# A change to a kernel

A Trainium2 kernel in raw Bass. Each change is traced through the code before it is run; then its result is given, and at the end why.

## The inputs

The reference program's inputs, by name, type and shape:

~~~text
x: float32 [64, 128, 256]
ctx_1024: float32 [64, 128, 256]
mask_BxSxS2_ff1: float32 [64, 128, 128]
g_xattn: float32 [1]
g_ffn: float32 [1]
L0_xattn_Wq: float32 [256, 256]
L0_xattn_bq: float32 [256]
L0_xattn_Wk: float32 [256, 256]
L0_xattn_bk: float32 [256]
L0_xattn_Wv: float32 [256, 256]
L0_xattn_bv: float32 [256]
L0_xattn_Wo: float32 [256, 256]
L0_xattn_bo: float32 [256]
L0_ffn_gate_w: float32 [8, 256]
L0_ffn_w_gate: float32 [8, 1024, 256]
L0_ffn_w_up: float32 [8, 1024, 256]
L0_ffn_w_down: float32 [8, 256, 1024]
~~~

## The kernel

This version passes the check below. Parts that the changes do not touch are left out, as marked.

~~~python
from contextlib import ExitStack
import concourse.bass as bass
from concourse import mybir
F32 = mybir.dt.float32
F32R = mybir.dt.float32r
F16 = mybir.dt.float16
BF16 = mybir.dt.bfloat16
ALU = mybir.AluOpType
ACT = mybir.ActivationFunctionType
AXX = mybir.AxisListType.X
B, S, D = 64, 128, 256
H, DH = 16, 16
E, FF, K = 8, 1024, 32
P = 128
DC = D // P
FC = FF // P
GB = 4
G = B // GB
T = GB * S
HU = 4
UB = H // HU
U = GB * UB
HC = P // DH
VP = 3 * DH
# ... lines 25 to 30 left out
class Chain:
    def __init__(self, eng, sem, base=0):
        self.eng, self.sem, self.base, self.n = eng, sem, base, 0
    def mark(self, ins):
        self.n += 1
        ins.then_inc(self.sem, 1)
    def settle(self):
        self.eng.wait_ge(self.sem, self.base + self.n)
    def link(self, ins):
        self.mark(ins)
        self.settle()
class Room:
    def __init__(self, nc, ctx, tag):
        self.nc, self.ctx, self.tag = nc, ctx, tag
    def sb(self, name, shape, dt):
        return self.ctx.enter_context(self.nc.sbuf_tensor(f"{self.tag}_{name}", shape, dt))
    def ps(self, name, shape, dt):
        return self.ctx.enter_context(self.nc.psum_tensor(f"{self.tag}_{name}", shape, dt))
    def sem(self, name):
        return self.ctx.enter_context(self.nc.semaphore(f"{self.tag}_{name}"))
def raw(ap):
    return ap.bitcast(F32)
def constants(nc, keep, a):
    c = {
        "id32": keep.sb("id32", [P, P], F32),
        "id16": keep.sb("id16", [P, P], F16),
# ... lines 57 to 63 left out
    with ExitStack() as ctx:
# ... lines 65 to 69 left out
        def _(sp):
# ... lines 71 to 73 left out
        def _(act):
# ... lines 75 to 77 left out
        def _(pool):
            chain = Chain(pool, pool_link)
# ... lines 80 to 85 left out
            for name in ("id32", "id16", "idb"):
                chain.mark(nc.gpsimd.affine_select(out=c[name][:], in_=c[name][:], compare_op=ALU.not_equal, fill=1.0,
                                                   base=0, pattern=[[-1, P]], channel_multiplier=1))
            for half in range(DC):
                v = c["own"][:, half, :, :]
                for sign, base in ((1, K * EC * half), (-1, K - 1 - K * EC * half)):
                    chain.link(nc.gpsimd.affine_select(out=v, in_=v, compare_op=ALU.is_ge, fill=0.0, base=base,
# ... lines 93 to 99 stand in the diff
        WN = ("q", "k", "v", "o")
        wraw = r.sb("wraw", [P, DC, D], F32)
        whi = {n: r.sb(f"w{n}hi", [P, DC, D], F32R) for n in WN}
        wlo = {n: r.sb(f"w{n}lo", [P, DC, D], F32R) for n in WN}
        gateT = r.sb("gateT", [P, DC, E], F32)
        bqk = r.sb("bqk", [P, 2, DC], F32)
        bvo = r.sb("bvo", [P, 2, D], F32)
        minus_half = r.sb("minus_half", [P, GB], F32)
        after = r.sb("after", [P, 4], F32)
        eps = r.sb("eps", [P, GB], F32)
        x_in = r.sb("x_in", [P, GB, D], F32)
        x_res = r.sb("x_res", [P, GB, D], F32)
# ... lines 112 to 118 stand in the diff
        rstd = r.sb("rstd", [P, 2, GB], F32)
        xn = r.sb("xn", [P, GB, D], F32)
        xnhi = r.sb("xnhi", [P, DC, T], F32R)
        xnlo = r.sb("xnlo", [P, DC, T], F32R)
        qhi = r.sb("qhi", [P, 2, DC, T], F32R)
        qlo = r.sb("qlo", [P, 2, DC, T], F32R)
        kk = r.sb("kk", [P, 2, DC, T], F32R)
        kb = [r.sb(f"kb{i}", [P, 2, DC, HC, 2 * S], F32R) for i in range(2)]
        v32 = r.sb("v32", [P, 2, D], F32)
        vr = r.sb("vr", [P, 2, D], F32)
# ... lines 129 to 137 stand in the diff
        on = r.sb("on", [P, 2, GB, D], F32)
# ... lines 139 to 145 stand in the diff
        lsum = r.sb("lsum", [P, GB], F32)
        score_ps = [r.ps(f"score{i}", [P, HU, S], F32) for i in range(2)]
        pT_ps = [r.ps(f"pT_ps{i}", [P, 2, HU, S], F16) for i in range(2)]
        o_ps = [r.ps(f"o_ps{i}", [P, 512], F32) for i in range(2)]
        m_ps = [r.ps(f"m_ps{i}", [P, 512], F32) for i in range(2)]
        w_loaded, w_split, w_link = r.sem("w_loaded"), r.sem("w_split"), r.sem("w_link")
        w_hi = r.sem("w_hi")
        const_loaded, bias_ready = r.sem("const_loaded"), r.sem("bias_ready")
# ... lines 154 to 166 stand in the diff
        pT_out = [r.sem("pT_out_even"), r.sem("pT_out_odd")]
        o_read, on_ready = r.sem("o_read"), r.sem("on_ready")
        oT_full, ohi_ready, o_split = r.sem("oT_full"), r.sem("ohi_ready"), r.sem("o_split")
        wo_full, x2_ready, stats2_ready, rstd2_ready, xln_ready = (
            r.sem(n) for n in ("wo_full", "x2_ready", "stats2_ready", "rstd2_ready", "xln_ready"))
        xres_biased = r.sem("xres_biased")
        xlnT_full, xlnT_out, lg_full, lg_out, lgx_ready, aff_ready = (
            r.sem(n) for n in ("xlnT_full", "xlnT_out", "lg_full", "lg_out", "lgx_ready", "aff_ready"))
        x2_stored, xln_stored = r.sem("x2_stored"), r.sem("xln_stored")
        x_v = a["x"].rearrange("(g b) p d -> g p b d", b=GB)
        y_v = a["ctxT"].rearrange("(c p) (g t) -> g p c t", p=P, t=T)
        mask_v = a["mask"].rearrange("(g b) q k -> g q b k", b=GB)
# ... lines 179 to 195 stand in the diff
            for n, name in enumerate(WN):
                if n:
                    sp.wait_ge(w_split, n)
                sp.dma_start(wraw[:], a[f"w{name}T"].rearrange("(c p) n -> p c n", p=P)).then_inc(w_loaded, 16)
            sp.dma_start(gateT[:], a["gateT"].rearrange("(c p) n -> p c n", p=P)).then_inc(const_loaded, 16)
            with nc.allow_non_contiguous_dma(reason="bias columns, once"):
                sp.dma_start(bqk[:, 0, :], a["bq"].rearrange("(c p) -> p c", p=P)).then_inc(const_loaded, 16)
# ... lines 203 to 235 stand in the diff
            sp.wait_ge(xln_stored, 16 * G)
        @block.gpsimd
        def _(pool):
# ... lines 239 to 242 left out
            pool.wait_ge(rstd_link, 1)
            pool.wait_ge(bias_ready, 1)
            def rsqrt(n, ready, done, base):
# ... lines 246 to 273 stand in the diff
            pe.wait_ge(w_split, 4)
            pe.wait_ge(const_loaded, 80)
            def three(out, whi_, wlo_, xhi_, xlo_, first, last):
# ... lines 277 to 285 stand in the diff
                    pair, t = b // 2, slice((b % 2) * S, (b % 2 + 1) * S)
                    u = (g - 1) * U + s
                    if s == 0:
                        pe.wait_ge(q_split, g * 2)
                    if s % (U // 2) == 0:
                        pe.wait_ge(k_spread[pair], g * 16 * 2 * HC)
                    if not isinstance(g, int) or g > 1 or s >= 2:
                        pe.wait_ge(negs_ready, u - 1)
                    q1 = qhi[:, old, ch, b * S:(b + 1) * S]
                    q2 = qlo[:, old, ch, b * S:(b + 1) * S]
# ... lines 296 to 339 stand in the diff
                                                           on[:, par, b, ch * P:(ch + 1) * P], c["id32"][:])
                            last.then_inc(oT_full, 1)
                    if has_c and C_WO <= s < C_WO + GB:
                        b = s - C_WO
                        if b == 0:
                            pe.wait_ge(o_split, (g - 1) * 2)
                        t = slice(b * S, (b + 1) * S)
# ... lines 347 to 349 left out
                        if b % 2:
                            last.then_inc(wo_full, 1)
                    if has_c and s == C_LNT:
                        pe.wait_ge(xln_ready, g - 1)
# ... lines 354 to 358 left out
                    if has_c and s == C_LG:
                        pe.wait_ge(xlnT_out, (g - 1) * 2)
                        for b in range(GB):
                            for ch in range(DC):
                                last = nc.tensor.matmul(m_ps[0][:, b * E:(b + 1) * E], xlnT[:, ch, b * S:(b + 1) * S],
                                                        gateT[:, ch, :], start=(ch == 0), stop=(ch == DC - 1))
# ... lines 365 to 375 stand in the diff
                                                           xn[:, b, ch * P:(ch + 1) * P], c["id32"][:])
                            last.then_inc(xnT_full, 1)
                    if has_a and s in (A_Q, A_K):
                        name, hi, lo, full = ("q", xnhi, xnlo, q_full) if s == A_Q else ("k", yhi, ylo, k_full)
                        if s == A_Q:
                            pe.wait_ge(xn_split, (g + 1) * 2)
                        else:
                            pe.wait_ge(y_split, (g + 1) * 2)
                            pe.wait_ge(yhi_ready, g + 1)
# ... lines 385 to 391 left out
                    if has_a and A_V <= s < A_V + GB:
                        b = s - A_V
                        if b == 0:
                            pe.wait_ge(k_split, (g + 1) * 2)
# ... lines 396 to 399 left out
                        if b % 2:
                            last.then_inc(v_full, 1)
            steps(pe, step)
        @block.scalar
        def _(act):
            for n, name in enumerate(WN):
# ... lines 406 to 444 stand in the diff
                        nc.scalar.activation(lgx[:], lg[:], ACT.Exp).then_inc(lg_out, 1)
# ... lines 446 to 459 stand in the diff
                        for ch in range(DC):
                            act.wait_ge(k_full, g * 2 + ch + 1)
                            if not isinstance(g, int) or g > 0:
                                for pair in range(2):
# ... lines 464 to 469 stand in the diff
            for n, name in enumerate(WN):
                dve.wait_ge(w_hi, n + 1)
                nc.vector.scalar_tensor_tensor(out=wlo[name][:], in0=wraw[:], scalar=-0.25 if name == "q" else 1.0,
                                               in1=whi[name][:], op0=ALU.mult, op1=ALU.subtract).then_inc(w_split, 1)
            dve.wait_ge(const_loaded, 80)
            nc.vector.tensor_scalar(bvo[:, 1, :], bvo[:, 1, :], c["tg"][:, 0:1], None, ALU.mult).then_inc(w_link, 1)
            nc.vector.tensor_scalar(bqk[:, 0, :], bqk[:, 0, :], -0.25, None, ALU.mult).then_inc(w_link, 1)
            dve.wait_ge(w_link, 2)
            nc.vector.tensor_copy(after[:, 0:2], bqk[:, 0, :]).then_inc(bias_ready, 1)
            def norm(x_tile, out, n, chain, ready, rstd_done, count, done):
                for b in range(GB):
                    chain.mark(nc.vector.bn_stats(stats[:, n, b, :], x_tile[:, b, :]))
                chain.settle()
                nc.vector.tensor_copy(after[:, 2 + n:3 + n], stats[:, n, 0, 0:1])
                for b in range(GB):
                    last = nc.vector.bn_aggr(mv[:, n, b, :], stats[:, n, b, :])
                last.then_inc(ready, 1)
            def normalise(x_tile, out, n, rstd_done, count, done):
                dve.wait_ge(rstd_done, count)
                for b in range(GB):
# ... lines 490 to 517 stand in the diff
                            last = nc.vector.tensor_tensor_reduce(
# ... lines 519 to 552 stand in the diff
                            nc.vector.tensor_tensor(olo[:, ch, :], m_ps[ch][:], ohi[:, ch, :], ALU.subtract).then_inc(o_split, 1)
                    if has_c and s in (C_WO + 1, C_WO + 3):
                        n = (s - C_WO) // 2
# ... lines 556 to 562 stand in the diff
                            in1=x_res[:, 2 * n:2 * n + 2, :], op0=ALU.mult, op1=ALU.add).then_inc(x2_ready, 1)
                    if has_c and s == C_WO + 3:
                        dve.wait_ge(x2_ready, (g - 1) * 2)
                        norm(x2, xln, 1, Chain(dve, ln2_link, (g - 2) * GB), stats2_ready, None, None, None)
                    if has_c and s == C_WO + 4:
                        if not isinstance(g, int) or g > 2:
                            dve.wait_ge(xln_stored, (g - 2) * 16)
                            dve.wait_ge(xlnT_full, (g - 2) * 2)
                        normalise(x2, xln, 1, rstd2_ready, g - 1, xln_ready)
                    if has_c and s == C_LG:
                        chain = Chain(dve, soft_link, (g - 2) * 5)
                        dve.wait_ge(lg_full, g - 1)
                        l3 = m_ps[0][:, 0:GB * E].rearrange("p (b e) -> p b e", e=E)
                        chain.link(nc.vector.tensor_reduce(lmax[:], l3, AXX, ALU.max))
                        nc.vector.tensor_tensor(lg[:], l3, lmax[:].unsqueeze(2).to_broadcast([P, GB, E]),
                                                ALU.subtract).then_inc(lgx_ready, 1)
                        dve.wait_ge(lg_out, g - 1)
# ... lines 580 to 584 left out
                    if has_a and s == A_XT:
                        for ch in range(DC):
                            dve.wait_ge(xnhi_ready, g * 2 + ch + 1)
                            nc.vector.tensor_tensor(xnlo[:, ch, :], m_ps[ch][:], xnhi[:, ch, :], ALU.subtract).then_inc(xn_split, 1)
                    if has_a and s == A_Q:
                        for ch in range(DC):
                            dve.wait_ge(qhi_ready, g * 2 + ch + 1)
                            nc.vector.scalar_tensor_tensor(out=qlo[:, par, ch, :], in0=m_ps[ch][:], scalar=bqk[:, 0, ch:ch + 1],
                                                           in1=qhi[:, par, ch, :], op0=ALU.add, op1=ALU.subtract).then_inc(q_split, 1)
                    if has_a and s == A_K:
                        for ch in range(DC):
                            dve.wait_ge(khi_ready, g * 2 + ch + 1)
                            nc.vector.scalar_tensor_tensor(out=kk[:, 1, ch, :], in0=m_ps[ch][:], scalar=bqk[:, 1, ch:ch + 1],
# ... lines 598 to 613 stand in the diff
        r = Room(nc, ctx, "g")
        work = r.sb("work", [P, RT, S], F32)
        top = r.sb("top", [P, RT, 8], F32)
        sel = r.sb("sel", [P, RT, S], F32)
        ones = r.sb("ones", [P, S], F32)
        rank = r.sb("rank", [P, RT, S], F32)
# ... lines 620 to 635 left out
        link, tr_full, pos_full, pos_out, aff_split = (r.sem(n) for n in ("link", "tr_full", "pos_full", "pos_out", "aff_split"))
        rank_ready = r.sem("rank_ready")
        x_loaded = [r.sem("x_loaded0"), r.sem("x_loaded1")]
# ... lines 639 to 642 left out
        xln_v = xln_dram.rearrange("(g b) p d -> g p b d", b=GB)
# ... lines 644 to 653 left out
        def _(sp):
            def load(g, par):
                sp.dma_start(xg[:, par], xln_v[g]).then_inc(x_loaded[par], 16)
            load(0, 0)
            load(1, 1)
            def step(g, par):
                sp.wait_ge(ghi_ready, (g + 1) * 4)
                sp.wait_ge(glo_ready, (g + 1) * 4)
                for x, t in ((0, ghi), (1, glo)):
                    for ch in range(DC):
                        dst = rows_dram[x, ch, g].rearrange("e p n -> p e n")
                        sp.dma_start(dst, raw(t[:, par, ch]).rearrange("p e b k -> p e (b k)")).then_inc(stored[par], 16)
# ... lines 666 to 678 left out
        def _(pe):
# ... lines 680 to 686 left out
            def step(g, par):
                pe.wait_ge(hot_ready, g + 1)
                pe.wait_ge(xlo_ready, g + 1)
                for ch in range(DC):
                    for n in range(2):
                        bank = x_ps[ch * 2 + n]
# ... lines 693 to 718 left out
        def _(act):
            def step(g, par):
                act.wait_ge(x_loaded[par], (g - par) * 8 + 16)
                if not isinstance(g, int) or g > 0:
                    act.wait_ge(x_full, g * 4)
                nc.scalar.activation(xhi[:], xg[:, par], ACT.Copy).then_inc(xhi_ready, 1)
                act.wait_ge(hot_ready, g + 1)
                if not isinstance(g, int) or g > 0:
                    act.wait_ge(g_full, g)
                nc.scalar.activation(hotb[:], hot[:, par].bitcast(F32), ACT.Copy).then_inc(hotb_ready, 1)
                for ch in range(DC):
                    for n in range(2):
                        act.wait_ge(x_full, g * 4 + ch * 2 + n + 1)
                        if later(g) and ch == 0 and n == 0:
                            act.wait_ge(stored[par], (g - par) * 32)
                        nc.scalar.activation(ghi[:, par, ch, :, 2 * n:2 * n + 2, :].rearrange("p e b k -> p b e k"),
                                             x_ps[ch * 2 + n][:], ACT.Copy).then_inc(ghi_ready, 1)
                act.wait_ge(hT_full, g + 1)
                nc.scalar.activation(c["onehotT"][:, bass.ds(g * GB, GB)], hT_ps[:], ACT.Copy).then_inc(hT_out, 1)
            pairs(act, step)
        @block.gpsimd
        def _(pool):
            def step(g, par):
                pool.wait_ge(xhi_ready, g + 1)
                nc.gpsimd.tensor_tensor(xlo[:], xg[:, par], xhi[:], ALU.subtract).then_inc(xlo_ready, 1)
            pairs(pool, step)
        @block.vector
        def _(dve):
            chain = Chain(dve, link)
# ... lines 748 to 795 left out
def experts(nc, c, a, rows_dram, out_dram):
    with ExitStack() as ctx:
# ... lines 798 to 808 left out
        yT = r.sb("yT", [P, DC, 512], F32)
# ... lines 810 to 814 left out
        w_loaded, w_hi, w_split = r.sem("w_loaded"), r.sem("w_hi"), r.sem("w_split")
        x_loaded = [r.sem("x_loaded0"), r.sem("x_loaded1")]
# ... lines 817 to 835 left out
        def _(sp):
# ... lines 837 to 877 left out
        def _(pe):
# ... lines 879 to 925 left out
        def _(act):
# ... lines 927 to 957 left out
        def _(dve):
# ... lines 959 to 997 left out
def combine(nc, c, a, x2_dram, rows_out_dram, y_dram):
    CB = 2
    with ExitStack() as ctx:
# ... lines 1001 to 1015 left out
        x2_v = x2_dram.rearrange("(n b) p d -> n p b d", b=CB)
        y_v = y_dram.rearrange("(n b) p d -> n p b d", b=CB)
# ... lines 1018 to 1029 left out
            def step(n, par):
                if later(n, 1):
                    sp.wait_ge(lo_ready, n - 1)
                    sp.wait_ge(y_ready, n - 1)
                sp.dma_start(rows[:, par], rows_v[n]).then_inc(loaded[par], 16)
                sp.dma_start(xres[:, par], x2_v[n]).then_inc(res_loaded[par], 16)
# ... lines 1036 to 1038 left out
            def step(n, par):
                if later(n, 1):
                    pool.wait_ge(full, n - 1)
                nc.gpsimd.tensor_copy(hot[:, par], c["onehotT"][:, bass.ds(n * CB, CB)]).then_inc(hot_ready, 1)
# ... lines 1043 to 1045 left out
            def step(n, par):
                act.wait_ge(gate_ready, n + 1)
                act.wait_ge(loaded[par], (n - par) * 8 + 16)
                if later(n, 1):
                    act.wait_ge(full, n - 1)
                for b in range(CB):
                    for h in range(DC):
                        last = nc.scalar.activation(rhi[:, par, b, h, :], rows[:, par, b, h, :], ACT.Copy,
                                                    scale=gate[:, par, b, h:h + 1])
                last.then_inc(hi_ready, 1)
                act.wait_ge(y_ready, n + 1)
                act.dma_start(y_v[n], y[:, par]).then_inc(stored[par], 16)
# ... lines 1058 to 1062 left out
            def step(n, par):
                pe.wait_ge(hot_ready, n + 1)
                pe.wait_ge(lo_ready, n + 1)
                if later(n, 1):
                    pe.wait_ge(y_ready, n - 1)
                for b in range(CB):
                    for h in range(DC):
                        for part, x in enumerate((rhi, rlo)):
                            last = nc.tensor.matmul(ps[par][:, b, :], hot[:, par, b, h, :], x[:, par, b, h, :],
                                                    start=(h == 0 and part == 0), stop=(h == DC - 1 and part == 1))
                last.then_inc(full, 1)
# ... lines 1074 to 1095 left out
def program(nc, a, y_dram):
    x2_dram = nc.dram_tensor("x2_scratch", [B, S, D], F32, kind="Internal").ap()
    xln_dram = nc.dram_tensor("xln_scratch", [B, S, D], F32, kind="Internal").ap()
# ... lines 1099 to 1128 left out
~~~

## The check

Each version is built for the chip and then run in the instruction-level simulator with its race detector on. The run must end, and the outputs must be finite and agree with the reference within bounds. A version can fail by a data race, a semaphore race, a deadlock, NaN or inf, wrong values, a read of memory that it has not written, or a refusal by the build. The simulator fills memory that was never written with NaN and refuses most reads of bytes that still belong to an earlier tile.

## Change 1, to the kernel above

~~~diff
--- before.py
+++ after.py
@@ -93,7 +93,7 @@
                                                        pattern=[[0, 3], [-sign * K, E]], channel_multiplier=sign))
             chain.settle()
     return c
-LT, LP = 3, 4
+LE, LH, LO, LT, LP, LD = 0, 2, 2, 4, 5, 6
 def attention(nc, c, a, x2_dram, xln_dram):
     with ExitStack() as ctx:
         r = Room(nc, ctx, "a")
@@ -112,7 +112,7 @@
         yT = r.sb("yT", [P, DC, T], F32)
         yhi = r.sb("yhi", [P, DC, T], F32R)
         ylo = r.sb("ylo", [P, DC, T], F32R)
-        mask = r.sb("mask", [P, GB, S], F32)
+        mask = wraw[:].rearrange("p c n -> p (c n)").rearrange("p (b q) -> p b q", b=GB)
         far = r.sb("far", [P, 2, GB, S], F32)
         stats = r.sb("stats", [P, 2, GB, 6], F32)
         mv = r.sb("mv", [P, 2, GB, 2], F32)
@@ -129,9 +129,9 @@
         v3 = r.sb("v3", [P, 2, GB, H, 3, DH], BF16)
         negs = r.sb("negs", [P, 2, HU, S], F32)
         negmax = r.sb("negmax", [P, 2, HU], F32)
-        prob = r.sb("prob", [P, 2, HU, S], F32)
-        sums = r.sb("sums", [P, 2, H], F32)
-        rinv = r.sb("rinv", [P, H], F32)
+        prob = r.sb("prob", [P, 4, HU, S], F32)
+        sums = r.sb("sums", [P, GB, H], F32)
+        rinv = r.sb("rinv", [P, 2, H], F32)
         phl = r.sb("phl", [P, 4, 2, HU, S], F16)
         pT = r.sb("pT", [P, 2, 2, HU, S], F16)
         osum = r.sb("osum", [P, 2, H // 2, DH], F32)
@@ -139,7 +139,7 @@
         ohi, olo = xnhi, xnlo
         x2 = r.sb("x2", [P, GB, D], F32)
         xln = r.sb("xln", [P, GB, D], F32)
-        xlnT = r.sb("xlnT", [P, DC, T], F32)
+        xlnT = x_in[:].rearrange("p b d -> p (b d)").rearrange("p (c t) -> p c t", c=DC)
         lg = r.sb("lg", [P, GB, E], F32)
         lgx = r.sb("lgx", [P, GB, E], F32)
         lmax = r.sb("lmax", [P, GB], F32)
@@ -154,13 +154,14 @@
         kb_zero = r.sem("kb_zero")
         x_loaded, y_loaded, mask_loaded, xres_loaded = (r.sem(n) for n in ("x_loaded", "y_loaded", "mask_loaded", "xres_loaded"))
         y_split, yhi_ready = r.sem("y_split"), r.sem("yhi_ready")
-        ln_link, ln2_link, v_link, soft_link, on_link = (r.sem(n) for n in ("ln_link", "ln2_link", "v_link", "soft_link", "on_link"))
+        ln_link, ln2_link, soft_link, on_link = (r.sem(n) for n in ("ln_link", "ln2_link", "soft_link", "on_link"))
         stats_ready, rstd_ready, xn_ready, rstd_link = (r.sem(n) for n in ("stats_ready", "rstd_ready", "xn_ready", "rstd_link"))
         xnT_full, xnhi_ready, xn_split = r.sem("xnT_full"), r.sem("xnhi_ready"), r.sem("xn_split")
         q_full, qhi_ready, q_split = r.sem("q_full"), r.sem("qhi_ready"), r.sem("q_split")
         k_full, khi_ready, k_split = r.sem("k_full"), r.sem("khi_ready"), r.sem("k_split")
         k_spread = [r.sem("k_spread0"), r.sem("k_spread1")]
         v_full, v_ready, far_ready = r.sem("v_full"), r.sem("v_ready"), r.sem("far_ready")
+        v32_ready, v1_ready, vr_ready, v2_ready = (r.sem(n) for n in ("v32_ready", "v1_ready", "vr_ready", "v2_ready"))
         score_full, negs_ready, prob_ready = r.sem("score_full"), r.sem("negs_ready"), r.sem("prob_ready")
         phi_ready, plo_ready = r.sem("phi_ready"), r.sem("plo_ready")
         pT_full, pv_done = r.sem("pT_full"), r.sem("pv_done")
@@ -179,17 +180,32 @@
         x2_v = x2_dram.rearrange("(g b) p d -> g p b d", b=GB)
         xln_v = xln_dram.rearrange("(g b) p d -> g p b d", b=GB)
         def steps(eng, step):
-            step(0, 0, True, False, False)
-            step(1, 1, True, True, False)
-            with eng.Fori(1, G // 2) as i:
-                step(i * 2, 0, True, True, True)
-                step(i * 2 + 1, 1, True, True, True)
-            step(G, 0, False, True, True)
-            step(G + 1, 1, False, False, True)
-        C_OT, C_WO, C_LNT, C_LG = 0, 2, 7, 9
-        C_RSTD = 5
-        A_XT, A_Q, A_K, A_V = 10, 12, 13, 14
-        SLOT = U + LP
+            step(-1, 1, False, False, False, True)
+            step(0, 0, True, False, False, True)
+            step(1, 1, True, True, False, True)
+            step(2, 0, True, True, True, True)
+            step(3, 1, True, True, True, True)
+            with eng.Fori(2, G // 2 - 1) as i:
+                step(i * 2, 0, True, True, True, True)
+                step(i * 2 + 1, 1, True, True, True, True)
+            step(G - 2, 0, True, True, True, True)
+            step(G - 1, 1, True, True, True, False)
+            step(G, 0, False, True, True, False)
+            step(G + 1, 1, False, False, True, False)
+        def by_head(t):
+            return t[:].rearrange("p b (h d) -> p (b h) d", d=DH)
+        def v_parts(par, n):
+            return [v3[:, par, 2 * n:2 * n + 2, :, i, :].rearrange("p b h d -> p (b h) d") for i in range(3)]
+        def lagging(g, s, lag, has_b, has_c):
+            if s >= lag:
+                return (s - lag, 1, (g - 1) * U + s - lag) if has_b else None
+            return (s - lag + U, 2, (g - 2) * U + s - lag + U) if has_c else None
+        def early(n, first):
+            return isinstance(n, int) and n < first
+        A_XT, A_Q, A_K, A_V = 0, 1, 3, 4
+        C_OT, C_WO, C_LNT, C_LG = 8, 9, 14, 15
+        C_RSTD = 13
+        L_STATS, L_Y, L_XN, A_FAR = 7, 8, 10, 3
         block = ctx.enter_context(nc.Block())
         @block.sync
         def _(sp):
@@ -203,33 +219,41 @@
                 sp.dma_start(bqk[:, 1, :], a["bk"].rearrange("(c p) -> p c", p=P)).then_inc(const_loaded, 16)
             sp.dma_start(bvo[:, 0, :], a["bv"].partition_broadcast(P)).then_inc(const_loaded, 16)
             sp.dma_start(bvo[:, 1, :], a["bo"].partition_broadcast(P)).then_inc(const_loaded, 16)
-            def step(g, par, has_a, has_b, has_c):
+            def step(g, par, has_a, has_b, has_c, has_l):
+                if has_l:
+                    if not early(g, 0):
+                        if not early(g, 3):
+                            sp.wait_ge(lg_full, g - 2)
+                        sp.wait_ge(y_split, (g + 1) * 2)
+                        sp.wait_ge(xn_ready, g + 1)
+                    sp.dma_start(x_in[:], x_v[g + 1]).then_inc(x_loaded, 16)
+                    sp.dma_start(yT[:], y_v[g + 1]).then_inc(y_loaded, 16)
                 if has_a:
-                    if not isinstance(g, int) or g > 0:
-                        sp.wait_ge(y_split, g * 2)
-                        sp.wait_ge(xn_ready, g)
+                    if not early(g, 1):
                         sp.wait_ge(far_ready, g)
-                    sp.dma_start(x_in[:], x_v[g]).then_inc(x_loaded, 16)
-                    sp.dma_start(yT[:], y_v[g]).then_inc(y_loaded, 16)
-                    sp.dma_start(mask[:], mask_v[g]).then_inc(mask_loaded, 16)
+                    else:
+                        sp.wait_ge(w_split, 4)
+                    sp.dma_start(mask, mask_v[g]).then_inc(mask_loaded, 16)
                 if has_c:
-                    if not isinstance(g, int) or g > 2:
+                    if not early(g, 3):
                         sp.wait_ge(x2_ready, (g - 2) * 2)
                     sp.dma_start(x_res[:], x_v[g - 2]).then_inc(xres_loaded, 16)
-                    sp.wait_ge(x2_ready, (g - 1) * 2)
-                    sp.dma_start(x2_v[g - 2], x2[:]).then_inc(x2_stored, 16)
-                    sp.wait_ge(xln_ready, g - 1)
-                    sp.dma_start(xln_v[g - 2], xln[:]).then_inc(xln_stored, 16)
-                if has_a:
-                    sp.wait_ge(k_split, (g + 1) * 2)
-                    for pair in range(2):
-                        if not isinstance(g, int) or g > 0:
+                for pair in range(2):
+                    if has_a:
+                        sp.wait_ge(k_split, (g + 1) * 2)
+                        if not early(g, 1):
                             sp.wait_ge(score_full, g * U - U // 2 + pair * U // 2)
                         for h in range(HC):
                             for x in range(2):
                                 sp.dma_start(raw(kb[pair][h * DH:(h + 1) * DH, x, :, h, :]),
                                              raw(kk[h * DH:(h + 1) * DH, x, :, pair * 2 * S:(pair + 1) * 2 * S])
                                              ).then_inc(k_spread[pair], 16)
+                    if has_c and pair == 0:
+                        sp.wait_ge(x2_ready, (g - 1) * 2)
+                        sp.dma_start(x2_v[g - 2], x2[:]).then_inc(x2_stored, 16)
+                if has_c:
+                    sp.wait_ge(xln_ready, g - 1)
+                    sp.dma_start(xln_v[g - 2], xln[:]).then_inc(xln_stored, 16)
             sp.wait_ge(kb_zero, 2)
             steps(sp, step)
             sp.wait_ge(x2_stored, 16 * G)
@@ -246,28 +270,35 @@
                 nc.gpsimd.tensor_tensor(rstd[:, n, :], mv[:, n, :, 1], eps[:], ALU.add).then_inc(rstd_link, 1)
                 pool.wait_ge(rstd_link, base)
                 nc.gpsimd.tensor_tensor(rstd[:, n, :], rstd[:, n, :], minus_half[:], ALU.pow).then_inc(done, 1)
-            def step(g, par, has_a, has_b, has_c):
-                if has_a:
-                    pool.wait_ge(stats_ready, g + 1)
-                    first = g if isinstance(g, int) and g < 2 else g + (g - 2)
-                    rsqrt(0, stats_ready, rstd_ready, first + 2)
-                    for h in range(DC):
-                        pool.wait_ge(yhi_ready, g + 1)
-                        nc.gpsimd.tensor_tensor(ylo[:, h, :], yT[:, h, :], yhi[:, h, :], ALU.subtract).then_inc(y_split, 1)
-                for s in range(U + 1):
-                    if has_b and s < U:
-                        u = (g - 1) * U + s
+            def step(g, par, has_a, has_b, has_c, has_l):
+                for s in range(U):
+                    if at := lagging(g, s, LO, has_b, has_c):
+                        v, back, u = at
                         pool.wait_ge(phi_ready, u + 1)
-                        nc.gpsimd.tensor_tensor(phl[:, s % 4, 1], prob[:, s % 2], phl[:, s % 4, 0],
+                        nc.gpsimd.tensor_tensor(phl[:, v % 4, 1], prob[:, v % 4], phl[:, v % 4, 0],
                                                 ALU.subtract).then_inc(plo_ready, 1)
+                    if has_l and s == L_STATS:
+                        pool.wait_ge(stats_ready, g + 2)
+                        rsqrt(0, stats_ready, rstd_ready, 1 + (g + 2) + (0 if early(g, 2) else g - 2))
+                    if has_l and s == L_Y:
+                        for h in range(DC):
+                            pool.wait_ge(yhi_ready, g + 2)
+                            nc.gpsimd.tensor_tensor(ylo[:, h, :], yT[:, h, :], yhi[:, h, :], ALU.subtract).then_inc(y_split, 1)
                     if has_c and s == 2:
                         pool.wait_ge(xres_loaded, (g - 1) * 16)
                         nc.gpsimd.tensor_tensor(x_res[:], x_res[:], bvo[:, 1:2, :].to_broadcast([P, GB, D]),
                                                 ALU.add).then_inc(xres_biased, 1)
                     if has_c and s == C_RSTD:
                         pool.wait_ge(stats2_ready, g - 1)
-                        before = G if isinstance(g, int) and g >= G else g + 1
-                        rsqrt(1, stats2_ready, rstd2_ready, 1 + before + (g - 1))
+                        norms = G if isinstance(g, int) and g >= G - 1 else g + 2
+                        rsqrt(1, stats2_ready, rstd2_ready, 1 + norms + (g - 1))
+                    if has_a and s in (A_V + 2, A_V + 4):
+                        n = (s - A_V) // 2 - 1
+                        v1, v2, v3_ = v_parts(par, n)
+                        pool.wait_ge(v1_ready, g * 2 + n + 1)
+                        nc.gpsimd.tensor_tensor(by_head(vr), by_head(v32), v1, ALU.subtract).then_inc(vr_ready, 1)
+                        pool.wait_ge(v2_ready, g * 2 + n + 1)
+                        nc.gpsimd.tensor_tensor(v3_, by_head(vr), v2, ALU.subtract).then_inc(v_ready, 1)
             steps(pool, step)
         @block.tensor
         def _(pe):
@@ -277,9 +308,8 @@
                 nc.tensor.matmul(out, whi_, xhi_, start=first, stop=False)
                 nc.tensor.matmul(out, whi_, xlo_, start=False, stop=False)
                 return nc.tensor.matmul(out, wlo_, xhi_, start=False, stop=last)
-            def step(g, par, has_a, has_b, has_c):
+            def step(g, par, has_a, has_b, has_c, has_l):
                 old = 1 - par
-                c_ = g - 2
                 def scores(s):
                     b, m = s // UB, s % UB
                     ch, h0 = m // 2, (m % 2) * HU
@@ -296,44 +326,42 @@
                     k1 = kb[pair][:, 0, ch, h0:h0 + HU, t]
                     k2 = kb[pair][:, 1, ch, h0:h0 + HU, t]
                     three(score_ps[s % 2][:], q1, q2, k1, k2, True, True).then_inc(score_full, 1)
-                def transposes(s):
-                    u = (g - 1) * U + s
+                def transposes(v, back, u):
                     pe.wait_ge(plo_ready, u + 1)
-                    if not isinstance(g, int) or g > 1 or s >= 2:
-                        pe.wait_ge(pT_out[s % 2], (g - 1) * (U // 2) + s // 2)
+                    if not early(u, 2):
+                        pe.wait_ge(pT_out[v % 2], (g - back) * (U // 2) + v // 2)
                     for part in range(2):
                         for h in range(HU):
-                            last = nc.tensor.transpose(pT_ps[s % 2][:, part, h, :], phl[:, s % 4, part, h, :], c["id16"][:])
+                            last = nc.tensor.transpose(pT_ps[v % 2][:, part, h, :], phl[:, v % 4, part, h, :], c["id16"][:])
                     last.then_inc(pT_full, 1)
-                def values(s):
-                    b, m = s // UB, s % UB
-                    u = (g - 1) * U + s
-                    if s == 0:
-                        pe.wait_ge(v_ready, g * 2)
-                    pe.wait_ge(pT_out[s % 2], (g - 1) * (U // 2) + s // 2 + 1)
-                    if m % 2 == 0 and (not isinstance(g, int) or g > 1 or s >= UB):
-                        pe.wait_ge(o_read, (g - 1) * GB * 2 + b * 2 + m // 2 - 1)
+                def values(v, back, u):
+                    b, m = v // UB, v % UB
+                    pe.wait_ge(v_ready, (g - back + 1) * 2)
+                    pe.wait_ge(pT_out[v % 2], (g - back) * (U // 2) + v // 2 + 1)
+                    if m % 2 == 0 and not early(u, UB):
+                        pe.wait_ge(o_read, (g - back) * GB * 2 + b * 2 + m // 2 - 1)
                     bank = o_ps[m // 2]
                     for h in range(HU):
                         at = ((m % 2) * HU + h) * VP
                         for part in range(2):
-                            last = nc.tensor.matmul(bank[:, at:at + VP], pT[:, s % 2, part, h, :],
-                                                    v3[:, old, b, m * HU + h, :, :].rearrange("p n d -> p (n d)"),
+                            last = nc.tensor.matmul(bank[:, at:at + VP], pT[:, v % 2, part, h, :],
+                                                    v3[:, old if back == 1 else par, b, m * HU + h, :, :].rearrange("p n d -> p (n d)"),
                                                     start=(part == 0), stop=(part == 1))
                     last.then_inc(pv_done, 1)
-                for s in range(SLOT):
-                    if has_b and s < U:
+                for s in range(U):
+                    if has_b:
                         scores(s)
-                    if has_b and 0 <= s - LT < U:
-                        transposes(s - LT)
-                    if has_b and 0 <= s - LP < U:
-                        values(s - LP)
+                    if at := lagging(g, s, LT, has_b, has_c):
+                        transposes(*at)
+                    if at := lagging(g, s, LP, has_b, has_c):
+                        values(*at)
                     if has_c and s == C_OT:
                         pe.wait_ge(on_ready, (g - 1) * GB * 2)
-                        if isinstance(g, int) and g > G:
-                            pe.wait_ge(lg_out, g - 2)
+                        if has_a:
+                            pe.wait_ge(v32_ready, (g + 1) * 2)
                         else:
-                            pe.wait_ge(v_ready, g * 2)
+                            pe.wait_ge(v32_ready, G * 2)
+                            pe.wait_ge(lgx_ready, g - 2)
                         for ch in range(DC):
                             for b in range(GB):
                                 last = nc.tensor.transpose(m_ps[ch][:, b * S:(b + 1) * S],
@@ -365,11 +393,11 @@
                         last.then_inc(lg_full, 1)
                     if has_a and s == A_XT:
                         pe.wait_ge(xn_ready, g + 1)
-                        if has_c:
-                            pe.wait_ge(lg_out, g - 1)
-                            pe.wait_ge(xlnT_out, (g - 1) * 2)
-                        elif g > 0:
-                            pe.wait_ge(v_ready, g * 2)
+                        if not early(g, 3):
+                            pe.wait_ge(lgx_ready, g - 2)
+                            pe.wait_ge(xlnT_out, (g - 2) * 2)
+                        elif not early(g, 1):
+                            pe.wait_ge(v32_ready, g * 2)
                         for ch in range(DC):
                             for b in range(GB):
                                 last = nc.tensor.transpose(m_ps[ch][:, b * S:(b + 1) * S],
@@ -406,39 +434,36 @@
                 act.wait_ge(w_loaded, 16 * (n + 1))
                 nc.scalar.activation(whi[name][:], wraw[:], ACT.Copy, scale=-0.25 if name == "q" else 1.0).then_inc(w_hi, 1)
             act.wait_ge(bias_ready, 1)
-            def step(g, par, has_a, has_b, has_c):
-                old = 1 - par
-                for s in range(SLOT):
-                    if has_b and s < U:
-                        u = (g - 1) * U + s
+            def step(g, par, has_a, has_b, has_c, has_l):
+                for s in range(U):
+                    if at := lagging(g, s, LE, has_b, has_c):
+                        v, back, u = at
+                        b, m = v // UB, v % UB
                         act.wait_ge(negs_ready, u + 1)
-                        if not isinstance(g, int) or g > 1 or s >= 2:
-                            act.wait_ge(plo_ready, u - 1)
-                        b, m = s // UB, s % UB
-                        if s % UB == 0 and (not isinstance(g, int) or g > 1 or b >= 2):
-                            act.wait_ge(on_ready, ((g - 1) * GB + b - 1) * 2)
+                        if not early(u, 4):
+                            act.wait_ge(plo_ready, u - 3)
+                        if m == 0 and not early(u, U):
+                            act.wait_ge(on_ready, (g - back - 1) * GB * 2 + (b + 1) * 2)
                         for h in range(HU):
-                            last = nc.scalar.activation(prob[:, s % 2, h, :], negs[:, s % 2, h, :], ACT.Exp, scale=-1.0,
-                                                        bias=negmax[:, s % 2, h:h + 1],
-                                                        accum_out=sums[:, b % 2, m * HU + h:m * HU + h + 1])
+                            last = nc.scalar.activation(prob[:, v % 4, h, :], negs[:, v % 2, h, :], ACT.Exp, scale=-1.0,
+                                                        bias=negmax[:, v % 2, h:h + 1],
+                                                        accum_out=sums[:, b, m * HU + h:m * HU + h + 1])
                         last.then_inc(prob_ready, 1)
-                    if has_b and 0 <= s - LT < U and (s - LT) % 2 == 0:
-                        v = s - LT
-                        u = (g - 1) * U + v
+                    if (at := lagging(g, s, LT, has_b, has_c)) and at[0] % 2 == 0:
+                        v, back, u = at
                         act.wait_ge(pT_full, u + 1)
-                        if not isinstance(g, int) or g > 1 or v >= 2:
+                        if not early(u, 2):
                             act.wait_ge(pv_done, u - 1)
                         nc.scalar.activation(pT[:, 0], pT_ps[0][:], ACT.Copy).then_inc(pT_out[0], 1)
                     if has_c and s == C_OT:
                         for ch in range(DC):
                             act.wait_ge(oT_full, (g - 2) * 2 + ch + 1)
-                            act.wait_ge(q_full, (g if not isinstance(g, int) or g < G else G) * 2)
+                            act.wait_ge(q_full, (g + 1 if has_a else G) * 2)
                             nc.scalar.activation(ohi[:, ch, :], m_ps[ch][:], ACT.Copy).then_inc(ohi_ready, 1)
                     if has_c and s == C_LNT:
                         for ch in range(DC):
                             act.wait_ge(xlnT_full, (g - 2) * 2 + ch + 1)
-                            if not isinstance(g, int) or g > 2:
-                                act.wait_ge(lg_full, g - 2)
+                            act.wait_ge(xn_ready, g + 2 if has_l else G)
                             nc.scalar.activation(xlnT[:, ch, :], m_ps[ch][:], ACT.Copy).then_inc(xlnT_out, 1)
                     if has_c and s == C_LG:
                         act.wait_ge(lgx_ready, g - 1)
@@ -446,14 +471,16 @@
                     if has_a and s == A_XT:
                         for ch in range(DC):
                             act.wait_ge(xnT_full, g * 2 + ch + 1)
-                            if has_c:
-                                act.wait_ge(wo_full, (g - 1) * 2)
-                            elif g > 0:
+                            if not early(g, 3):
+                                act.wait_ge(wo_full, (g - 2) * 2)
+                            elif not early(g, 1):
                                 act.wait_ge(q_full, g * 2)
                             nc.scalar.activation(xnhi[:, ch, :], m_ps[ch][:], ACT.Copy).then_inc(xnhi_ready, 1)
                     if has_a and s == A_Q:
                         for ch in range(DC):
                             act.wait_ge(q_full, g * 2 + ch + 1)
+                            if not early(g, 2):
+                                act.wait_ge(score_full, (g - 1) * U)
                             nc.scalar.activation(qhi[:, par, ch, :], m_ps[ch][:], ACT.Identity,
                                                  bias=bqk[:, 0, ch:ch + 1]).then_inc(qhi_ready, 1)
                     if has_a and s == A_K:
@@ -464,6 +491,15 @@
                                     act.wait_ge(k_spread[pair], g * 16 * 2 * HC)
                             nc.scalar.activation(kk[:, 0, ch, :], m_ps[ch][:], ACT.Identity,
                                                  bias=bqk[:, 1, ch:ch + 1]).then_inc(khi_ready, 1)
+                    if has_a and s in (A_V + 2, A_V + 4):
+                        n = (s - A_V) // 2 - 1
+                        v1, v2, _ = v_parts(par, n)
+                        act.wait_ge(v32_ready, g * 2 + n + 1)
+                        if not early(g, 2):
+                            act.wait_ge(pv_done, (g - 1) * U)
+                        nc.scalar.activation(v1, by_head(v32), ACT.Copy).then_inc(v1_ready, 1)
+                        act.wait_ge(vr_ready, g * 2 + n + 1)
+                        nc.scalar.activation(v2, by_head(vr), ACT.Copy).then_inc(v2_ready, 1)
             steps(act, step)
         @block.vector
         def _(dve):
@@ -490,28 +526,16 @@
                     last = nc.vector.tensor_scalar(out[:, b, :], x_tile[:, b, :], mv[:, n, b, 0:1], rstd[:, n, b:b + 1],
                                                    ALU.subtract, ALU.mult)
                 last.then_inc(done, 1)
-            def step(g, par, has_a, has_b, has_c):
+            def step(g, par, has_a, has_b, has_c, has_l):
                 old = 1 - par
-                if has_a:
-                    dve.wait_ge(x_loaded, (g + 1) * 16)
-                    norm(x_in, xn, 0, Chain(dve, ln_link, g * GB), stats_ready, None, None, None)
-                    dve.wait_ge(y_loaded, (g + 1) * 16)
-                    if not isinstance(g, int) or g > 0:
-                        dve.wait_ge(v_full, g * 2)
-                    nc.vector.tensor_copy(yhi[:], yT[:]).then_inc(yhi_ready, 1)
-                    dve.wait_ge(mask_loaded, (g + 1) * 16)
-                    nc.vector.tensor_scalar(far[:, par], mask[:], -1.0, -1e9, ALU.add, ALU.mult).then_inc(far_ready, 1)
-                    if not isinstance(g, int) or g > 0:
-                        dve.wait_ge(xnT_full, g * 2)
-                    normalise(x_in, xn, 0, rstd_ready, g + 1, xn_ready)
-                for s in range(SLOT + 2):
-                    if has_b and s < U:
+                for s in range(U):
+                    if has_b:
                         u = (g - 1) * U + s
                         b = s // UB
                         dve.wait_ge(score_full, u + 1)
                         if s == 0:
                             dve.wait_ge(far_ready, g)
-                        if not isinstance(g, int) or g > 1 or s >= 2:
+                        if not early(u, 2):
                             dve.wait_ge(prob_ready, u - 1)
                         nc.vector.tensor_copy(after[:, s % 2:s % 2 + 1], score_ps[s % 2][:, 0, 0:1])
                         for h in range(HU):
@@ -519,34 +543,48 @@
                                 out=negs[:, s % 2, h, :], in0=score_ps[s % 2][:, h, :], in1=far[:, old, b, :], scale=1.0,
                                 scalar=3.0e38, op0=ALU.add, op1=ALU.min, accum_out=negmax[:, s % 2, h:h + 1])
                         last.then_inc(negs_ready, 1)
-                    if has_b and 0 <= s - 1 < U:
-                        v = s - 1
-                        u = (g - 1) * U + v
+                    if at := lagging(g, s, LH, has_b, has_c):
+                        v, back, u = at
                         dve.wait_ge(prob_ready, u + 1)
-                        if not isinstance(g, int) or g > 1 or v >= 4:
+                        if not early(u, 4):
                             dve.wait_ge(pT_full, u - 3)
-                        nc.vector.tensor_copy(phl[:, v % 4, 0], prob[:, v % 2]).then_inc(phi_ready, 1)
-                    if has_b and 0 <= s - LT < U and (s - LT) % 2:
-                        v = s - LT
-                        u = (g - 1) * U + v
+                        nc.vector.tensor_copy(phl[:, v % 4, 0], prob[:, v % 4]).then_inc(phi_ready, 1)
+                    if (at := lagging(g, s, LT, has_b, has_c)) and at[0] % 2:
+                        v, back, u = at
                         dve.wait_ge(pT_full, u + 1)
-                        if not isinstance(g, int) or g > 1 or v >= 2:
+                        if not early(u, 2):
                             dve.wait_ge(pv_done, u - 1)
                         nc.vector.tensor_copy(pT[:, 1], pT_ps[1][:]).then_inc(pT_out[1], 1)
-                    v = s - LP - 1
-                    if has_b and 0 <= v < U and v % 2:
-                        u = (g - 1) * U + v
+                    if (at := lagging(g, s, LD, has_b, has_c)) and at[0] % 2:
+                        v, back, u = at
                         b, half = v // UB, (v % UB) // 2
+                        n = (g - back) * (U // 2) + (v - 1) // 2
                         hs = slice(half * HC, (half + 1) * HC)
-                        chain = Chain(dve, on_link, (g - 1) * (U // 2) + (v - 1) // 2)
+                        chain = Chain(dve, on_link, n)
+                        chain.mark(nc.vector.reciprocal(rinv[:, b % 2, hs], sums[:, b, hs]))
                         dve.wait_ge(pv_done, u + 1)
                         nc.vector.tensor_reduce(osum[:, half], o_ps[half][:, 0:HC * VP].rearrange("p (h n d) -> p h d n", n=3, d=DH),
                                                 AXX, ALU.add).then_inc(o_read, 1)
-                        chain.link(nc.vector.reciprocal(rinv[:, hs], sums[:, b % 2, hs]))
-                        dve.wait_ge(o_read, (g - 1) * GB * 2 + b * 2 + half + 1)
+                        chain.settle()
+                        dve.wait_ge(o_read, n + 1)
                         nc.vector.tensor_tensor(
-                            on[:, old, b, half * P:(half + 1) * P].rearrange("p (h d) -> p h d", d=DH), osum[:, half],
-                            rinv[:, hs].unsqueeze(2).to_broadcast([P, HC, DH]), ALU.mult).then_inc(on_ready, 1)
+                            on[:, old if back == 1 else par, b, half * P:(half + 1) * P].rearrange("p (h d) -> p h d", d=DH),
+                            osum[:, half], rinv[:, b % 2, hs].unsqueeze(2).to_broadcast([P, HC, DH]), ALU.mult).then_inc(on_ready, 1)
+                    if has_a and s == A_FAR:
+                        dve.wait_ge(mask_loaded, (g + 1) * 16)
+                        nc.vector.tensor_scalar(far[:, par], mask, -1.0, -1e9, ALU.add, ALU.mult).then_inc(far_ready, 1)
+                    if has_l and s == L_STATS:
+                        dve.wait_ge(x_loaded, (g + 2) * 16)
+                        norm(x_in, xn, 0, Chain(dve, ln_link, (g + 1) * GB), stats_ready, None, None, None)
+                    if has_l and s == L_Y:
+                        dve.wait_ge(y_loaded, (g + 2) * 16)
+                        if has_a:
+                            dve.wait_ge(v_full, (g + 1) * 2)
+                        nc.vector.tensor_copy(yhi[:], yT[:]).then_inc(yhi_ready, 1)
+                    if has_l and s == L_XN:
+                        if has_a:
+                            dve.wait_ge(xnT_full, (g + 1) * 2)
+                        normalise(x_in, xn, 0, rstd_ready, g + 2, xn_ready)
                     if has_c and s == C_OT:
                         for ch in range(DC):
                             dve.wait_ge(ohi_ready, (g - 2) * 2 + ch + 1)
@@ -556,7 +594,7 @@
                         dve.wait_ge(wo_full, (g - 2) * 2 + n + 1)
                         if n == 0:
                             dve.wait_ge(xres_biased, g - 1)
-                            if not isinstance(g, int) or g > 2:
+                            if not early(g, 3):
                                 dve.wait_ge(x2_stored, (g - 2) * 16)
                         nc.vector.scalar_tensor_tensor(
                             out=x2[:, 2 * n:2 * n + 2, :], in0=m_ps[n][:].rearrange("p (b d) -> p b d", b=2), scalar=c["tg"][:, 0:1],
@@ -598,16 +636,11 @@
                                                            in1=kk[:, 0, ch, :], op0=ALU.add, op1=ALU.subtract).then_inc(k_split, 1)
                     if has_a and s in (A_V + 1, A_V + 3):
                         n = (s - A_V) // 2
-                        chain = Chain(dve, v_link, (g * 2 + n) * 4)
                         dve.wait_ge(v_full, g * 2 + n + 1)
-                        part = [v3[:, par, 2 * n:2 * n + 2, :, i, :].rearrange("p b h d -> p (b h) d") for i in range(3)]
-                        flat = lambda t: t[:].rearrange("p b (h d) -> p (b h) d", d=DH)
-                        chain.link(nc.vector.tensor_tensor(v32[:], m_ps[n][:].rearrange("p (b d) -> p b d", b=2),
-                                                           bvo[:, 0:1, :].to_broadcast([P, 2, D]), ALU.add))
-                        chain.link(nc.vector.tensor_copy(part[0], flat(v32)))
-                        chain.link(nc.vector.tensor_tensor(flat(vr), flat(v32), part[0], ALU.subtract))
-                        chain.link(nc.vector.tensor_copy(part[1], flat(vr)))
-                        nc.vector.tensor_tensor(part[2], flat(vr), part[1], ALU.subtract).then_inc(v_ready, 1)
+                        if not early(g, 1) or n:
+                            dve.wait_ge(v_ready, g * 2 + n)
+                        nc.vector.tensor_tensor(v32[:], m_ps[n][:].rearrange("p (b d) -> p b d", b=2),
+                                                bvo[:, 0:1, :].to_broadcast([P, 2, D]), ALU.add).then_inc(v32_ready, 1)
             steps(dve, step)
 def gather(nc, c, a, xln_dram, rows_dram):
     with ExitStack() as ctx:
~~~

### Trace

1. Hunks in order.
- Lags become `LE, LH, LO, LT, LP, LD = 0, 2, 2, 4, 5, 6`.
- `mask` becomes a view of `wraw`, and `xlnT` a view of `x_in`.
- `prob` grows to 4 slots, `sums` to GB rows, `rinv` to 2.
- `v_link` goes; `v32_ready, v1_ready, vr_ready, v2_ready` arrive.
- `steps` gains step −1 and `has_l`; helpers `lagging` and `early` arrive; the A and C slots move.
- SP is reordered. Pool's `rsqrt` and ylo move to `has_l` slots, and it takes part of the V split.
- PE, ACT and DVE carry units across steps. ACT takes two V copies; DVE prefetches group g+1.

2. Trips. Steps run −1, 0, 1, 2, 3, then i=2..6 gives 4..13, then 14, 15, 16, 17. U=16, so SLOT shrinks to 16 and tails run in the next step. At LD=6, s=5 of step g gives `(15, 2, (g-2)*U+15)`, the last unit of group g−2. Step 17 has has_b false, so only s<lag yields work and it drains group 15. Step 1 has has_c false, so its s<lag yields None. Each unit appears once per engine.

3. View sizes. `mask`: DC·D=512 = GB·S. `xlnT`: GB·D=1024 = DC·T. SBUF changes by −2048 −4096 +4096 +128 +64 bytes, so it shrinks.

4. Can the mask DMA overwrite live weights? At g=0 SP does `sp.wait_ge(w_split, 4)`. The fourth w_split is the DVE read of `wraw`, which itself waited w_hi 4, the ACT read. Later loads wait `far_ready, g`. Ordered.

5. x_in as xlnT. Step g loads x for g+1 after `lg_full, g - 2`, the router matmul of step g−1 (its C_LG brings lg_full to g−2), and after `xn_ready, g + 1`. ACT overwrites at s=14 after `xn_ready, g + 2`, made by L_XN at s=10. With has_l, the previous lg read is covered through SP's wait and x_loaded. In steps 15 to 17 no load occurs, and ACT waits xn_ready 16 beside xlnT_full. Is the previous lg matmul then open? ACT passed `lgx_ready, g-1` in the previous step's C_LG, and DVE makes that after lg_full. This closes it.

6. PSUM m_ps order in a step: XT 0, Q 1, K 3, V 4–7, OT 8, WO 9–12, LNT 14, LG 15. XT at g=3 waits lgx_ready 1 and xlnT_out 2, both from step 2. At g=2 it waits v32_ready 4. The DVE subtract carrying lgx_ready is the last printed read of bank 0; Exp reads `lg` in SBUF. OT waits `v32_ready, (g+1)*2`. In steps 16 and 17 it waits lgx_ready 14 and 15, the counts of steps 15 and 16. The Q-to-K release sits in left-out, unchanged lines.

7. xnhi shared with ohi. OT on ACT waits q_full (g+1)·2, after this group's Q reads; at 16 and 17 it waits 32. XT waits wo_full (g−2)·2: at g=3 that is 2, step 2's total. xnlo and olo follow their hi semaphores on DVE.

8. V pipeline. DVE at s=5 writes v32 (n=0). ACT at s=6 copies v1 and waits vr_ready; Pool at s=6 subtracts, waits v2_ready, then increments v_ready. DVE at s=7 waits `v_ready, g*2 + 1`. Could these block one another? Pool at s=6 first needs phi of v=4, issued by DVE at s=6, before DVE's s=7 wait. ACT's exp at s=6 needs negs from DVE at s=6. At s=8 Pool does ylo first, needing yhi, which DVE copies at s=8 after v_full from PE at s=7; ACT's OT copy needs v32_ready from DVE at s=7. No cycle.

9. V buffers. vr is rewritten only after v1_ready of the next half, which ACT issues behind its v2 read; ACT is strict FIFO per the Trainium skill's tensor-engine page. The Pool read-back of vr stands behind v2_ready, itself behind vr_ready, so Pool's own read after write is waited. v3[par] was last read by group g−2, ending at s=4; ACT waits pv_done (g−1)·16, exactly its total. Operands are all SBUF, so Pool is legal here.

10. Attention rings. Exp of u waits plo_ready u−3, so unit u−4 has left the prob slot; phi read it before plo. phl slot reuse waits pT_full u−3. sums row b waits on_ready (g−2)·8+(b+1)·2, the previous group's same batch. rinv is now read after `chain.settle()` on on_link n+1, and the sums writes are covered by prob_ready seen at LH. For o_ps, b=1, m=0 waits count 1, made by v=1; the next group's v=0 waits (g−1)·8−1, made by v=13 at s=3, before its use at s=5.

11. `on` and `v3` parity: back 1 uses old, back 2 uses par, matching group g−2. `on[old]` is first rewritten at s=7; its transposes ran in step g−1 at s=8, and DVE then waited ohi_ready there.

12. rstd_link bases. Step −1: 1+1=2. Step 2: 1+4+0=5 for x; then at C_RSTD 1+4+1=6. Step 3: 1+5+1=7. Step 15: 1+16+14=31; step 16: 1+16+15=32. All equal the running totals, so each wait covers its own add.

13. SP order. In step g, pair 1 waits score_full 16g and the xln store waits s=13 work; the next x load needs lg_full of s=15. All stem from step g, while x_loaded is needed only at s=7 of step g+1. Pool's xres wait at s=2 needs only step g−1 facts. Pair 1 of kb is needed at s=8, after DMAs issued at the end of the previous step. Nothing waits forward. Each load of x, yT, mask and x_res has one transfer in flight per semaphore value waited on, because release waits imply the earlier wait.

14. qhi[par] waits score_full (g−1)·16, the last read by group g−2. yhi waits v_full (g+1)·2. far[par] was last read by DVE in step g−1; ACT's Exp waits negs_ready of those reads, and DVE waits prob_ready (g−1)·16 at s=1, before it rewrites far at s=3. Removed `c_` and `old` have no printed use left; left-out lines cannot be judged.

15. Forecast. No fault was found in counts, aliases or wait order. The riskiest access is ACT writing xlnT over x_in in the last steps; `act.wait_ge(lgx_ready, g - 1)` of the preceding step closes its reuse and `xn_ready` closes the x read. The version should pass.

Verdict before the run: it passes the check (chance of passing: 82 in 100).

### Result

The version passed the check.

## Why change 1 passed

A near version deadlocked:

~~~text
DeadlockException: Deadlock detected!
simulate(): machine quiescent with 27 timeline(s) still parked — deadlock:
  core 0 I-1595: parked on SemWait { wait: SyncWait { sync_type: semaphore, id: 149, ant_name: Some("a_pT_out_even"), wait_mode: sem_ge_imm, wait_value: Some(7), wait_reg: None }, receive_overhead_ns: 12 }
  core 0 I-206: parked on SemWait { wait: SyncWait { sync_type: semaphore, id: 132, ant_name: Some("a_k_split"), wait_mode: sem_ge_imm, wait_value: Some(6), wait_reg: None }, receive_overhead_ns: 0 }
[cut]
~~~

From that version to this one:

~~~diff
--- before.py
+++ after.py
@@ -131,5 +131,5 @@
         negmax = r.sb("negmax", [P, 2, HU], F32)
         prob = r.sb("prob", [P, 4, HU, S], F32)
-        sums = r.sb("sums", [P, 2, H], F32)
+        sums = r.sb("sums", [P, GB, H], F32)
         rinv = r.sb("rinv", [P, 2, H], F32)
         phl = r.sb("phl", [P, 4, 2, HU, S], F16)
@@ -443,10 +443,10 @@
                         if not early(u, 4):
                             act.wait_ge(plo_ready, u - 3)
-                        if m == 0 and not early(u, 2 * UB):
-                            act.wait_ge(on_ready, (g - back) * GB * 2 + (b - 1) * 2)
+                        if m == 0 and not early(u, U):
+                            act.wait_ge(on_ready, (g - back - 1) * GB * 2 + (b + 1) * 2)
                         for h in range(HU):
                             last = nc.scalar.activation(prob[:, v % 4, h, :], negs[:, v % 2, h, :], ACT.Exp, scale=-1.0,
                                                         bias=negmax[:, v % 2, h:h + 1],
-                                                        accum_out=sums[:, b % 2, m * HU + h:m * HU + h + 1])
+                                                        accum_out=sums[:, b, m * HU + h:m * HU + h + 1])
                         last.then_inc(prob_ready, 1)
                     if (at := lagging(g, s, LT, has_b, has_c)) and at[0] % 2 == 0:
@@ -562,5 +562,5 @@
                         hs = slice(half * HC, (half + 1) * HC)
                         chain = Chain(dve, on_link, n)
-                        chain.mark(nc.vector.reciprocal(rinv[:, b % 2, hs], sums[:, b % 2, hs]))
+                        chain.mark(nc.vector.reciprocal(rinv[:, b % 2, hs], sums[:, b, hs]))
                         dve.wait_ge(pv_done, u + 1)
                         nc.vector.tensor_reduce(osum[:, half], o_ps[half][:, 0:HC * VP].rearrange("p (h n d) -> p h d n", n=3, d=DH),
~~~

The riskiest place is the Exp wait at s=0. ACT issues it before that step's `xnhi` and `pT[:, 0]` copies, while the lagged finish of older batches now runs in the next step.

The near version kept two `sums` rows and waited `(g - back) * GB * 2 + (b - 1) * 2`. At g=2, s=0 that is 8−2=6: batch 2 of group 0. Its unit v=11 is finished by DVE at lag 6, which is step 2, s=1. But DVE at s=0 first runs A_XT and waits for `xnhi_ready`, which ACT issues after the blocked Exp. That is the cycle.

The message fits. SP is parked on k_split 6, which is `(g + 1) * 2` at g=2. The wait on pT_out_even 7 is likely PE in `values` for v=12 at s=1 (6+1); ACT owes that copy at s=0, behind the Exp.

With `sums` of GB rows, `act.wait_ge(on_ready, (g - back - 1) * GB * 2 + (b + 1) * 2)` asks for 2 at that point: batch 0, whose v=3 finished in step 1 at s=9. For b=1, 2, 3 the needed work ends at s=13 of the step before, then s=1 and s=5 of the same step, always before s=4, 8, 12. The rule comes from the code's engine order; the two printed waits agree with it, while the waits of ACT and DVE are not among the printed lines.

On a chip. No chip run of this version is shown, and a pass in the simulator leaves that open.

The trace in hindsight. The forecast was right. Step 10 came closest: it read the new `sums` bound correctly as the previous group's same batch, which settles reuse of the row. It did not ask when DVE makes that count, and step 8's "No cycle" tested only the V pipeline around s=5 to 8, so the s=0 loop between ACT and DVE was left untested. Step 15 named the xlnT alias as riskiest; that access is ordered, but the near run broke at `sums`. Step 6 left the Q-to-K release to unprinted lines, and step 14 said such lines cannot be judged. The result settles both for the simulator only.

To carry over. When a software pipeline's tail moves into the next step, take each ring-reuse wait, find the step and slot where the awaited count is made, and check that its engine does not first wait for work queued behind that wait.
